# A change to a kernel

A Trainium2 kernel in raw Bass. Each change is traced through the code before it is run; then its result is given, and at the end why.

## The inputs

From the reference program:

~~~python
kernel_name = 'mk_gnn_resnorm_d4_gnn_r8_68a773'
~~~

The reference program's inputs, by name, type and shape:

~~~text
x: float32 [6250, 128]
src: int32 [106250]
dst: int32 [106250]
edge_type_8: int32 [106250]
edge_weight: float32 [106250]
L0_gnn_coef1: float32 [8, 4]
L0_gnn_bases1: float32 [4, 128, 128]
L0_gnn_loopw1: float32 [128, 128]
L0_gnn_bias1: float32 [128]
L0_gnn_coef2: float32 [8, 4]
L0_gnn_bases2: float32 [4, 128, 128]
L0_gnn_loopw2: float32 [128, 128]
L0_gnn_bias2: float32 [128]
L0_gnn_coef3: float32 [8, 4]
L0_gnn_bases3: float32 [4, 128, 128]
L0_gnn_loopw3: float32 [128, 128]
L0_gnn_bias3: float32 [128]
L1_gnn_W: float32 [128, 256]
L1_gnn_b: float32 [128]
L2_gnn_w1: float32 [8, 128, 128]
L2_gnn_sl1: float32 [128, 128]
L2_gnn_b1: float32 [128]
L2_gnn_w2: float32 [8, 128, 128]
L2_gnn_sl2: float32 [128, 128]
L2_gnn_b2: float32 [128]
L3_gnn_W: float32 [128, 256]
L3_gnn_b: float32 [128]
~~~

## The kernel

This version passes the check below. Parts that the changes do not touch are left out, as marked.

~~~python
import concourse.bass as bass
from concourse import mybir
from contextlib import ExitStack
F32 = mybir.dt.float32
BF16 = mybir.dt.bfloat16
U8 = mybir.dt.uint8
I32 = mybir.dt.int32
ALU = mybir.AluOpType
ACT = mybir.ActivationFunctionType
AX = mybir.AxisListType
DVE = mybir.EngineType.DVE
SP = mybir.EngineType.SP
D = 128
N_NODES = 6250
N_EDGES = 106250
N_RELS = 8
N_BASES = 4
WIN = 16
KEYS = WIN * N_RELS
HALF = 8
RING = 2 * HALF
BLOCKS = 8
BLOCK = 104
TILES = BLOCKS * BLOCK
TURNS = TILES // RING
QUAD = 4
QUADS = TURNS // QUAD
CHUNK = 512
SUB = CHUNK // D
CHUNKS = -(-N_NODES // CHUNK)
NP = CHUNKS * CHUNK
# ... lines 32 to 37 left out
MAX_PASSES = -(-N_NODES // WIN)
# ... lines 39 to 43 left out
OCTS = D // SPAN
LOWS = -(-N_NODES // OCTS)
COLS = OCTS * LOWS
PER_OCT = 2675
OCT_SHIFT = 19
assert all(n * PER_OCT >> OCT_SHIFT == n // LOWS for n in range(N_NODES))
WINDOWS = NP // SPAN
LANES = WINDOWS // D
# ... lines 52 to 57 left out
WEIGHTS_FROM = 4
# ... lines 59 to 61 left out
FILLS = WINDOWS // 2
HALVES = FILLS // 4
# ... lines 64 to 67 left out
PIECE = 448
# ... lines 69 to 77 left out
NATURAL = KEYS + LOWS
REL, MEAN = "relational", "mean"
LAYERS = [
    dict(kind=REL, src="x", lin=0, add=("x",), norm=False, fills=None),
    dict(kind=REL, src="h", lin=1, add=("h",), norm=False, fills=(0, 0)),
    dict(kind=REL, src="h", lin=2, add=("h", "x"), norm=True, fills=(0, 1)),
    dict(kind=MEAN, mean=0, weighted=True, norm=True),
    dict(kind=REL, src="x", lin=3, add=(), norm=False, fills=(1, 0)),
    dict(kind=REL, src="h", lin=4, add=("x",), norm=True, fills=(1, 1)),
    dict(kind=MEAN, mean=1, weighted=False, norm=True),
# ... lines 88 to 94 left out
def chunk_loop(eng, step):
    with eng.Fori(0, CHUNKS // 4) as i:
# ... lines 97 to 100 left out
def edge_passes(eng, P, more, before, turn, opened=None, moved=None):
    with eng.If(more > 0):
        with eng.Fori(0, more) as p:
            if opened:
                opened(p)
            with eng.Fori(0, TURNS) as i:
                turn(i, eng.snap(P * (before * TURNS) + p * TURNS + i))
            if moved:
                moved(p)
def edge_chunks(nc, eng, P, more, before, turn, round_end, step, last, lag):
    def rounds(c):
        start = eng.value_load(round_end[0:1, bass.ds(c, 1)], min_val=0, max_val=TURNS)
        end = eng.value_load(round_end[0:1, bass.ds(c + 1, 1)], min_val=0, max_val=TURNS)
        with eng.If(start < end):
            with eng.Fori(0, end - start) as n:
                i = nc.s_assert_within(start + n, min_val=0, max_val=TURNS - 1,
                                       skip_runtime_bounds_check_because="rounds before end, which is TURNS at most")
                turn(i, eng.snap(P * (before * TURNS) + more * TURNS + i))
# ... lines 119 to 121 left out
    with eng.Fori(lag // 2, CHUNKS // 2) as n:
# ... lines 123 to 127 left out
def extra_slices(eng, more_slices, run, after=None):
    with eng.If(more_slices > 0):
        with eng.Fori(0, more_slices) as p:
# ... lines 131 to 133 left out
def is_chunk(c):
    return type(c) is not int or 0 <= c < CHUNKS
def range_of(c):
    return [c in chunks for chunks in RANGE_CHUNKS].index(True)
def blocks_of(c):
    return -(-LAST // D) if type(c) is int and c == CHUNKS - 1 else SUB
# ... lines 140 to 143 left out
def build(nc, x, x_cols, src, src_cols, dst, etype, weight_cols, coefs, bases, loops, rel_ws, mean_ws, biases, mean_biases, out):
    with ExitStack() as ctx:
        def sb(name, shape, dt=F32):
            return ctx.enter_context(nc.sbuf_tensor(name, shape, dt))
# ... lines 148 to 159 left out
        nodes = {"x": xT, "h": hT}
        bulk = sb("bulk", [D, 3 * RING * D + 3 * D * LANES])
        rows_in = bulk[:, 0:RING * D].rearrange("p (s d) -> p s d", d=D)
        onehot = bulk[:, RING * D:2 * RING * D].rearrange("p (s n) -> p s n", n=KEYS)
        sums = bulk[:, 2 * RING * D:3 * RING * D].rearrange("p (h r t v) -> p h r t v", h=2, r=N_RELS, v=WIN)
        scratch = bulk[:, 3 * RING * D:3 * RING * D + 3 * D * LANES]
        a_in = [bulk[:, n * WIDE:(n + 1) * WIDE] for n in range(A_BUFS)]
# ... lines 167 to 175 stand in the diff
                                 .rearrange("p (c e) -> p c e", e=D) for n in range(3))
        lane_hot = scratch[:, 0:STEP_COLS * D // 2].bitcast(BF16).rearrange("p (c n) -> p c n", n=D)
        group_hot = scratch[:, STEP_COLS * D // 2:STEP_COLS * (D + 14) // 2].bitcast(BF16).rearrange("p (c n) -> p c n", n=14)
        srcT_i = sb("srcT_i", [D, TILES + RING], I32)
        low = sb("low", [BLOCK, BLOCKS])
        high = sb("high", [BLOCK, BLOCKS])
# ... lines 182 to 185 left out
        passes = sb("passes", [1, 2], I32)
# ... lines 187 to 199 left out
        above = sb("above", [D, D])
# ... lines 201 to 205 left out
        need = sb("need", [D, 1])
# ... lines 207 to 216 left out
        share = sb("share", [D, BLOCKS_OF])
        lent = sb("lent", [D, 2, D])
        lend_at = sb("lend_at", [1, QUADS * D], I32)
        ident = sb("ident", [128, 128])
        ones = sb("ones", [128, 128])
        iota = sb("iota", [128, NATURAL + D])
# ... lines 223 to 229 stand in the diff
        bias = sb("bias", [D, 5])
        mean_bias = sb("mean_bias", [PARTS, 2 * D])
        bias_part = sb("bias_part", [PARTS, 2 * D], BF16)
        bias_part_f = sb("bias_part_f", [PARTS, PARTS, 2 * D])
        bias_parts = sb("bias_parts", [PARTS, 2 * D], BF16)
        ones_bf = sb("ones_bf", [PARTS, D], BF16)
        coef_row = sb("coef_row", [1, 3 * N_RELS * N_BASES])
        coef = sb("coef", [128, 3, N_RELS, N_BASES])
# ... lines 238 to 255 left out
        weights_in, late_weights_in = sem("weights_in"), sem("late_weights_in")
# ... lines 257 to 274 left out
        steps_in, wgt_in, edges_out, weights_turned, weights_kept, weights_out = (
            sem("steps_in"), sem("wgt_in"), sem("edges_out"), sem("weights_turned"), sem("weights_kept"), sem("weights_out"))
# ... lines 277 to 282 left out
        hots_made, filled, fill_kept = sem("hots_made"), sem("filled"), sem("fill_kept")
# ... lines 284 to 306 left out
        GATHER_PASS = 16 * TURNS
        def count(P, p, layers_before, i):
            return P * (layers_before * TURNS) + p * TURNS + i
        rows_from = [x] + [tables[(l - 1) % 2] for l in range(1, len(LAYERS))]
        def gathers(s):
            return GATHER_PASS - 16 * QUADS if s == RING - 1 else GATHER_PASS
        def apart(eng):
            eng.sem_inc(waits_passed, 1)
        def store(eng, l, c, j):
            eng.wait_ge(rows_ready, c + (l * CHUNKS + 5))
            if 1 < l < len(LAYERS) - 1 and type(c) is int and c == CHUNKS - 1:
# ... lines 318 to 321 left out
            elif type(c) is int and c == CHUNKS - 1:
# ... lines 323 to 326 left out
        def slices_of(eng):
            eng.wait_ge(slices_set, 1)
            return eng.value_load(slices[0:1, 1:2], min_val=0, max_val=MAX_SLICES - 1)
        @block.sync
        def _(sp):
# ... lines 332 to 340 left out
            P = sp.value_load(passes[0:1, 0:1], min_val=1, max_val=MAX_PASSES)
            def fetch(l, n, K):
# ... lines 343 to 345 left out
                for first in range(0, D, LOADED):
                    _, offsets = nc.values_load_multi_w_load_instructions(
                        lend_at[0:1, n * D + first:n * D + first + LOADED], engines=[SP], min_val=0, max_val=(N_NODES - 1) * ROW_BYTES,
                        skip_runtime_bounds_check_because="sources are numbers of nodes")
# ... lines 350 to 360 left out
            def table_part(n):
                def part_of(rows_of, parts, k):
                    return rows_of * k // parts, rows_of * (k + 1) // parts
                first, end = part_of(STEPS + 1, QUADS, n)
                sp.dma_start(edge_rows[first:end, 0:D].bitcast(I32), reaching(src, first, end)).then_inc(edges_out, 16)
                first, end = part_of(WHOLE, QUADS, n)
                sp.dma_start(edge_rows[first:end, D:2 * D].bitcast(I32), reaching(dst, first, end)).then_inc(edges_out, 16)
                if n >= WEIGHTS_FROM:
                    sp.wait_ge(weights_out, 32)
                    first, end = part_of(WHOLE, QUADS - WEIGHTS_FROM, n - WEIGHTS_FROM)
                    sp.dma_start(edge_rows[first:end, 2 * D:3 * D], reaching(weight_flat, first, end)).then_inc(edges_out, 16)
            def lend_passes(l):
                if l:
                    for j in range(2):
# ... lines 375 to 387 stand in the diff
                    apart(sp)
                by_row = matrix.rearrange("(n c) -> n c", c=COLS)
                T = sp.snap(pass_of * A_TILES)
                for r, (a, b) in enumerate(RANGES):
                    for n in range(DST_BLOCKS):
                        t = r * DST_BLOCKS + n
# ... lines 394 to 399 left out
            for l, layer in enumerate(LAYERS):
# ... lines 401 to 404 left out
                if m == 0:
                    more_slices = slices_of(sp)
                for h in range(2):
                    sp.wait_ge(messaged[h], sp.snap(P * (REL_BEFORE[l] * TURNS) + 1))
                    apart(sp)
                def restored():
                    if m == 0:
                        sp.wait_ge(list_turned, (more_slices + 2) * LIST_ROUNDS)
                        apart(sp)
                first = sp.snap((more_slices + 1) * m)
                extra_slices(sp, more_slices,
                             lambda p: load_adjacency(adjacency[2], sp.snap(first + p + 1), sp.snap(first + p)), restored)
                load_adjacency(adjacency[m], first, sp.snap(first + more_slices))
# ... lines 418 to 420 left out
        def _(pool):
# ... lines 422 to 424 left out
            nc.gpsimd.iota(iota[:, 0:KEYS].rearrange("p (r v) -> p r v", v=WIN), [[1, N_RELS], [N_RELS, WIN]],
                           base=0, channel_multiplier=0, allow_small_or_imprecise_dtypes=True).then_inc(consts_set, 1)
            nc.gpsimd.iota(iota[:, KEYS:NATURAL], [[1, LOWS]], base=0, channel_multiplier=0,
# ... lines 428 to 431 left out
            nc.gpsimd.affine_select(out=ident[:, :], in_=ident[:, :], compare_op=ALU.not_equal, fill=1.0, base=0,
# ... lines 433 to 442 left out
            pool.sem_inc(lists_lowered, 1)
            pool.wait_ge(src_in, 16)
            pool.wait_ge(passes_set, 1)
            P = pool.value_load(passes[0:1, 0:1], min_val=1, max_val=MAX_PASSES)
            more = pool.value_load(passes[0:1, 1:2], min_val=0, max_val=MAX_PASSES - 1)
            def gather_lists():
                for g in range(LANES):
                    nc.gpsimd.indirect_dma_start(
                        out=landed_f[:, g, :, :].rearrange("p t e -> p (t e)"), out_offset=None, in_=edge_rows,
                        in_offset=bass.IndirectOffsetOnAxis(ap=at_i[:, g:g + 1], axis=0)).then_inc(lists_in, 16)
            def gather_again(n, built, passed):
                pool.wait_ge(at_set, pool.snap(n + 1))
                apart(pool)
# ... lines 456 to 462 stand in the diff
                pool.wait_ge(a_counted, pool.snap(passed * A_TILES + 4))
                apart(pool)
                gather_lists()
                pool.wait_ge(keys_ready, pool.snap(n + 1))
                apart(pool)
                pool.inc_swdge_sem([lists_in], [16 * LANES], mode="sub")
                pool.sem_inc(lists_lowered, 1)
            for l, layer in enumerate(LAYERS):
                r = REL_BEFORE[l]
                if layer["kind"] == MEAN:
                    m = layer["mean"]
                    if m == 0:
                        more_slices = slices_of(pool)
                    first = pool.snap((more_slices + 1) * m)
                    def restored():
                        if m == 0:
                            gather_again(more_slices + 1, more_slices + 1, more_slices)
                    extra_slices(pool, more_slices, lambda p: gather_again(first + p + 1, first + p + 1, first + p), restored)
                    continue
                rows_of = x if l == 0 else tables[(l - 1) % 2]
                with pool.Fori(0, P) as p:
                    pool.sem_inc(pass_opened, 1)
                    k = pool.snap(count(P, p, r, 0))
# ... lines 486 to 488 left out
                    for i in range(TURNS):
# ... lines 490 to 498 left out
                                ).then_inc(gathered[s], 16)
                    with pool.If(p < more):
                        pool.wait_ge(summed[3], count(P, p, r, TURNS) + 1)
                        apart(pool)
                        for h in range(2):
                            pool.inc_swdge_sem(gathered[HALF * h:HALF * (h + 1)], [gathers(s) for s in range(HALF * h, HALF * (h + 1))],
# ... lines 505 to 512 stand in the diff
            act.sem_inc(evacuated[2], 1)
            act.sem_inc(evacuated[3], 1)
            act.sem_inc(acc_set, 2)
            act.sem_inc(x_kept, 2)
            act.sem_inc(x_rows_kept, 2)
            act.sem_inc(fill_kept, 1)
            for j in range(2):
                act.sem_inc(rows_dma[j], 16)
                act.sem_inc(a_out[j], 16)
# ... lines 522 to 535 left out
               .then_inc(steps_in, 16)
            act.dma_start(next_i[BLOCK - 1:BLOCK, BLOCKS - 1, D - 1:D], dst[TILES * D - 1:TILES * D].rearrange("(o e) -> o e", o=1))\
               .then_inc(steps_in, 16)
            for b in range(2):
                act.wait_ge(turned_in, b + 2)
                act.activation(keyT[:, b * 4 * BLOCK:(b + 1) * 4 * BLOCK], SUM[b][:, 0:4 * BLOCK], ACT.Copy).then_inc(tables_set, 1)
            act.wait_ge(turned_in, 4)
# ... lines 543 to 549 stand in the diff
                act.wait_ge(back_turned, c + (stage * CHUNKS + 5))
                act.activation(xT[:, held(c)], bank[:, 0:blocks_of(c) * D], ACT.Copy).then_inc(x_kept, 1)
            def start_acc(layer, c, j):
                act.wait_ge(acc_lin, c + (REL_BEFORE[LAYERS.index(layer)] * CHUNKS + 1))
                at = cols(c) if layer is LAYERS[0] else held(c)
                act.activation(acc[:, at], LIN[j % 2][:, 0:at.size], ACT.Identity,
                               bias=bias[:, layer["lin"]:layer["lin"] + 1]).then_inc(acc_set, 1)
            def keep_weights():
                act.wait_ge(lanes_set, 3)
                act.dma_start(edge_rows[WHOLE:STEPS + 1, D:2 * D].bitcast(I32), far_i[:, :]).then_inc(edges_out, 16)
                act.dma_start(edge_rows[WHOLE:STEPS + 1, 2 * D:3 * D], ones[0:REACH, :]).then_inc(edges_out, 16)
# ... lines 561 to 571 left out
                for turn_of, (t, first, end) in enumerate(ROUND_GROUPS):
                    act.wait_ge(list_turned, n * LIST_ROUNDS + (turn_of + 1))
                    apart(act)
                    act.activation((low_key, row_key, weight_of)[t][:, first * D:end * D],
                                   DENSE[turn_of % 4][:, 0:(end - first) * D], ACT.Copy).then_inc(list_kept, 1)
            def keep_fill(matrix, H, at, f):
                s = f // 2
# ... lines 579 to 585 stand in the diff
                    act.wait_ge(fill_kept, H * 4 + (f + 2))
                    apart(act)
                    act.dma_start(matrix.rearrange("(w p n) -> p w n", p=D, n=LOWS)[:, bass.ds(at * 8 + 4 * s, 4), :],
                                  staged[s].rearrange("p (w n) -> p w n", w=4)).then_inc(a_out[s], 16)
            def build_again(B):
                with act.Fori(0, HALVES) as at:
                    H = act.snap(B * HALVES + at)
                    for f in range(4):
                        keep_fill(adjacency[2], H, at, f)
            act.wait_ge(passes_set, 1)
            act.wait_ge(round_ends_set, 1)
            P = act.value_load(passes[0:1, 0:1], min_val=1, max_val=MAX_PASSES)
            more = act.value_load(passes[0:1, 1:2], min_val=0, max_val=MAX_PASSES - 1)
            more_slices = None
            for l, layer in enumerate(LAYERS):
                rel = layer["kind"] == REL
                r = REL_BEFORE[l]
                if rel:
# ... lines 604 to 619 left out
                    def evacuate_filling(i, k):
                        m, part_of = layer["fills"]
                        for h in range(2):
                            at = act.snap(i * 2 + (part_of * 2 * TURNS + h))
                            H = act.snap(at + (more_slices + 1) * HALVES) if m else at
                            evacuate_half(h, k, lambda f: keep_fill(adjacency[m], H, at, f))
                            for f in (2, 3):
                                keep_fill(adjacency[m], H, at, f)
# ... lines 628 to 633 stand in the diff
                        keep_lists(act.snap(first + p + 1))
                        build_again(act.snap(first + p + 1))
                    def restored():
                        if m == 0:
                            keep_lists(act.snap(more_slices + 1))
                    extra_slices(act, more_slices, again, restored)
                def buffer_free(c, j, n):
                    act.wait_ge(rows_dma[j], n * 16 + (16 * dma_before(l, j) + 16))
                if not layer["norm"]:
                    def rows_out(c, j, n, end):
                        if l == 0 and type(c) is int and c == 0:
# ... lines 645 to 656 left out
                    edge_passes(act, P, more, r, evacuate)
                    edge_chunks(nc, act, P, more, r, evacuate_filling if layer["fills"] else evacuate, round_end, rows_out,
# ... lines 659 to 694 left out
                if rel:
                    edge_passes(act, P, more, r, evacuate)
                    edge_chunks(nc, act, P, more, r, evacuate_filling, round_end, norm_step, CHUNKS + 3, LAG)
                else:
                    for c in range(CHUNKS + 3):
                        norm_step(c, c % 2, None, None)
        @block.tensor
        def _(pe):
            for q in (1, 3):
                pe.sem_inc(summed[q], 1)
# ... lines 705 to 711 stand in the diff
            pe.sem_inc(back_turned, 4)
            pe.wait_ge(consts_set, 7)
            pe.wait_ge(low_set, 1)
            for b in range(2):
                for c in range(4):
                    nc.tensor.matmul(MSG[b][0:1, c * BLOCK:(c + 1) * BLOCK], low[:, 4 * b + c:4 * b + c + 1],
# ... lines 718 to 728 left out
            nc.tensor.matmul(AGG[:, 0:3 * N_RELS * N_BASES], ones[0:1, :], coef_row[:, :],
                             start=True, stop=True).then_inc(turned_in, 1)
            def back(layer, c, j, end):
# ... lines 732 to 734 left out
                if layer["kind"] == REL:
                    m, part_of = layer["fills"]
                    kept = (TURNS if end is None else end) * 8 + (part_of * 8 * TURNS + 1)
                    pe.wait_ge(fill_kept, pe.snap(kept + (more_slices + 1) * FILLS) if m else kept)
# ... lines 739 to 745 left out
            def own(layer, c, j):
                r = REL_BEFORE[LAYERS.index(layer)]
                pe.wait_ge(acc_set, c + (r * CHUNKS + 1))
                at = cols(c) if layer is LAYERS[0] else held(c)
                nc.tensor.matmul(LIN[j % 2][:, 0:at.size], loop_w[:, layer["lin"], :],
                                 nodes[layer["src"]][:, at], start=True, stop=True).then_inc(acc_lin, 1)
            def turn_lists(n):
                pe.wait_ge(keys_ready, n + 1)
                apart(pe)
                for turn_of, (t, first, end) in enumerate(ROUND_GROUPS):
                    if turn_of >= 4:
                        pe.wait_ge(list_kept, n * LIST_ROUNDS + (turn_of - 3))
                        apart(pe)
                    for g in range(first, end):
                        last = nc.tensor.transpose(DENSE[turn_of % 4][:, (g - first) * D:(g - first + 1) * D],
                                                   landed_f[:, g, t, :], ident[:, :])
# ... lines 762 to 774 stand in the diff
                with pe.Fori(0, HALVES) as at:
                    H = pe.snap(B * HALVES + at)
                    for f in range(4):
                        fill(H, f, weighted)
            def multiply(pass_of, m, between=None):
                T = pe.snap(pass_of * A_TILES)
# ... lines 781 to 817 left out
            P = pe.value_load(passes[0:1, 0:1], min_val=1, max_val=MAX_PASSES)
            more = pe.value_load(passes[0:1, 1:2], min_val=0, max_val=MAX_PASSES - 1)
            more_slices = None
            for l, layer in enumerate(LAYERS):
                rel = layer["kind"] == REL
                r = REL_BEFORE[l]
                if rel:
# ... lines 825 to 835 left out
                            pe.wait_ge(y_kept, CHUNKS * KEPT_BEFORE[l])
                        chunk_loop(pe, lambda c, j, n: own(layer, c, j))
                    if l == 1:
                        turn_lists(0)
                    if layer["lin"] < 3:
                        W = mix_w
# ... lines 842 to 847 stand in the diff
                    def messages_filling(i, k):
                        m, part_of = layer["fills"]
# ... lines 850 to 856 stand in the diff
                        lent_there = pe.snap((k + 1) // QUAD * 16 + 1)
                        for h in range(2):
                            for q in (2 * h, 2 * h + 1):
                                pe.wait_ge(onehot_ready[q], k + 1)
                                pe.wait_ge(evacuated[(q + 2) % 4], k + 1)
                                for t in range(4):
# ... lines 863 to 875 left out
                            for n in range(N_RELS):
                                if between and n == N_RELS // 2:
                                    between(h, 2)
                                last = nc.tensor.matmul(MSG[h][:, 0:HALF * WIN], W[:, n, :],
                                                        sums[:, h, n, :, :].rearrange("p t v -> p (t v)"),
                                                        start=(n == 0), stop=(n == N_RELS - 1))
# ... lines 882 to 884 left out
                else:
# ... lines 886 to 890 left out
                    if m == 0:
                        more_slices = slices_of(pe)
                    first = pe.snap((more_slices + 1) * m)
                def mix_sums(c, j):
                    pe.wait_ge(range_kept, pe.snap((first + more_slices) * PIECES + (RANGES[range_of(c)][1] + 1)))
# ... lines 896 to 899 left out
                    for s in range(blocks_of(c)):
                        nc.tensor.matmul(OWN[:, s * D:(s + 1) * D], ones_bf[:, :], bias_parts[:, m * D:(m + 1) * D],
                                         start=True, stop=False)
                        at = c * CHUNK + s * D
                        nc.tensor.matmul(OWN[:, s * D:(s + 1) * D], xT[:, at:at + D], mean_wT[:, m, 0, :], start=False, stop=True)
                        last = nc.tensor.matmul(LIN[j][:, s * D:(s + 1) * D], acc[:, at:at + D], mean_wT[:, m, 1, :],
# ... lines 906 to 923 left out
                def mark_steps():
# ... lines 925 to 931 left out
                    nc.tensor.matmul(AGG[:, 64:64 + LANES], above[:, :], counts[:, :], start=True, stop=True)
# ... lines 933 to 935 left out
                def rel_step(c, j, n, end):
# ... lines 937 to 940 left out
                    if l == 0 and type(c) is int and c < 2:
# ... lines 942 to 947 left out
                if rel:
                    edge_passes(pe, P, more, r, messages, opened)
                    opened(more)
                    edge_chunks(nc, pe, P, more, r, messages_filling if layer["fills"] else messages, round_end, rel_step,
                                CHUNKS + 3 if layer["norm"] else CHUNKS + 1, LAG if layer["norm"] else SHORT_LAG)
                else:
# ... lines 954 to 957 left out
                    def restored():
                        if m == 0:
                            turn_lists(pe.snap(more_slices + 1))
                    extra_slices(pe, more_slices, again, restored)
                    multiply(pe.snap(first + more_slices), m, mean_step)
# ... lines 963 to 965 left out
        def _(dve):
# ... lines 967 to 971 left out
            dve.sem_inc(added, RING)
            dve.sem_inc(rows_ready, 4)
            dve.sem_inc(a_counted, A_BUFS)
            dve.sem_inc(range_kept, 1)
            dve.sem_inc(degrees_kept, 1)
# ... lines 977 to 992 left out
            for n, more in enumerate((WIN, 0)):
                ins = nc.vector.tensor_scalar(span_i[:, n:n + 1], span_row[:, 0:1], float(more), None, ALU.add)
# ... lines 995 to 998 left out
            nc.vector.tensor_scalar(passes[:, :], span_i[:, :], WIN.bit_length() - 1, None,
# ... lines 1000 to 1004 left out
            nc.vector.scalar_tensor_tensor(type_f[:, :, :].rearrange(flat), dst_f[:, :, :].rearrange(flat), float(N_RELS),
# ... lines 1006 to 1023 left out
            P = dve.value_load(passes[0:1, 0:1], min_val=1, max_val=MAX_PASSES)
            more = dve.value_load(passes[0:1, 1:2], min_val=0, max_val=MAX_PASSES - 1)
            more_slices = None
            for l, layer in enumerate(LAYERS):
                rel = layer["kind"] == REL
                r = REL_BEFORE[l]
                if rel and layer["lin"] < 3:
# ... lines 1031 to 1033 left out
                    for b in range(N_BASES):
                        for e in range(N_RELS):
# ... lines 1036 to 1038 left out
                            else:
                                ins = nc.vector.scalar_tensor_tensor(mix_w[:, e, :], basis[:, n, b, :], by, mix_w[:, e, :],
                                                                     ALU.mult, ALU.add)
                        if b < N_BASES - 1:
                            link(ins)
                    ins.then_inc(part, 1)
                if rel:
# ... lines 1046 to 1052 stand in the diff
                    nc.vector.tensor_copy(ones_bf[:, :], ones[0:PARTS, 0:D]).then_inc(folded, 1)
                    for n in range(PARTS):
                        link(nc.vector.tensor_copy(bias_part[:, :], mean_bias[:, :]))
                        link(nc.vector.tensor_copy(bias_part_f[:, n, :], bias_part[:, :]))
                        link(nc.vector.tensor_tensor(mean_bias[:, :], mean_bias[:, :], bias_part_f[:, n, :], ALU.subtract))
                    link(nc.vector.tensor_scalar(mean_bias[:, :], bias_part_f[:, 0, :], ident[0:PARTS, 0:1], None, ALU.mult))
                    for n in range(1, PARTS):
# ... lines 1060 to 1063 left out
                def onehots(h, i, k):
                    dve.wait_ge(summed[2 * h + 1], k + 1)
                    each = [D, 4, KEYS]
                    for q in (2 * h, 2 * h + 1):
                        nc.vector.tensor_tensor(onehot[:, 4 * q:4 * q + 4, :], IOTA[:, 0:KEYS].unsqueeze(1).broadcast_to(each),
                                                keyT[:, bass.ds(i * RING + 4 * q, 4)].unsqueeze(2).broadcast_to(each),
                                                ALU.is_equal).then_inc(onehot_ready[q], 1)
                def adds(h, i, k):
                    _, starts = nc.values_load_multi_w_load_instructions(
                        window[0:1, bass.ds(i * RING + HALF * h, HALF)], engines=[DVE], min_val=0, max_val=NP - WIN,
                        skip_runtime_bounds_check_because="starts are destinations, held to NP - WIN on the chip")
                    dve.wait_ge(messaged[h], k + 2)
                    for s in range(HALF):
                        dve.wait_ge(added, k * RING + (RING + HALF * h + s))
                        at = bass.ds(starts[s], WIN)
                        nc.vector.tensor_tensor(acc[:, at], MSG[h][:, s * WIN:(s + 1) * WIN], acc[:, at],
                                                ALU.add).then_inc(added, 1)
                def mark_steps():
# ... lines 1082 to 1096 left out
                    nc.vector.tensor_scalar(above[:, :], iota[:, NATURAL:NATURAL + D], lane[:, 0:1], None, ALU.is_gt)\
# ... lines 1098 to 1124 left out
                def key_lists(n):
                    done = dve.snap(n * 4) if type(n) is not int else n * 4
                    if type(n) is not int:
                        dve.wait_ge(lists_lowered, n)
                        apart(dve)
                    dve.wait_ge(lists_in, 16 * LANES if type(n) is int else 2 * 16 * LANES)
                    dve.wait_ge(lanes_set, 2)
                    source, target = landed_i[:, :, 0, :], landed_i[:, :, 1, :]
                    octant = row_key[:, :].bitcast(I32).rearrange("p (g e) -> p g e", e=D)
                    nc.vector.tensor_scalar(octant, source, float(PER_OCT), None, ALU.mult).then_inc(list_step, 1)
                    dve.wait_ge(list_step, done + 1)
                    nc.vector.tensor_scalar(octant, octant, OCT_SHIFT, None, ALU.logical_shift_right).then_inc(list_step, 1)
                    dve.wait_ge(list_step, done + 2)
                    nc.vector.scalar_tensor_tensor(landed_f[:, :, 0, :], octant, -float(LOWS), source, ALU.mult, ALU.add).then_inc(list_step, 1)
                    nc.vector.scalar_tensor_tensor(landed_f[:, :, 1, :], target, float(OCTS), octant, ALU.mult, ALU.add).then_inc(list_step, 1)
# ... lines 1140 to 1150 stand in the diff
                        if weighted:
                            for n in range(2):
                                ins = nc.vector.tensor_scalar(row_hots[f][:, n, :], IOTA[:, NATURAL:NATURAL + D],
                                                              row_key[:, bass.ds(w + n, 1)], weight_of[:, bass.ds(w + n, 1)],
                                                              ALU.is_equal, ALU.mult)
                        else:
                            each = [D, 2, D]
                            ins = nc.vector.tensor_tensor(row_marks[f], IOTA[:, NATURAL:NATURAL + D].unsqueeze(1).broadcast_to(each),
                                                          row_key[:, bass.ds(w, 2)].unsqueeze(2).broadcast_to(each), ALU.is_equal)
                        ins.then_inc(hots_made, 1)
                def build_again(B, weighted):
                    with dve.Fori(0, HALVES) as at:
                        hots(dve.snap(B * HALVES + at), at, weighted)
                def count_in(pass_of, between=None):
                    T = dve.snap(pass_of * A_TILES)
                    for r, (a, b) in enumerate(RANGES):
# ... lines 1167 to 1186 left out
                        for s in range(b - a):
                            at = slice((a + s) * PIECE, (a + s + 1) * PIECE)
                            nc.vector.tensor_tensor(acc[:, at], DENSE[s][:, 0:PIECE], acc[:, at], ALU.add).then_inc(range_kept, 1)
# ... lines 1190 to 1193 left out
                        of = slice(a * PIECE // D, b * PIECE // D)
                        nc.vector.tensor_tensor(degrees[:, of], LIN[0][:, 0:wide // D], degrees[:, of], ALU.add).then_inc(degrees_kept, 1)
                        if between:
                            dve.wait_ge(degrees_kept, dve.snap(pass_of * len(RANGES) + (r + 2)))
                            apart(dve)
                            nc.vector.tensor_scalar(share[:, of], degrees[:, of], 1.0, None, ALU.max).then_inc(share_step, 1)
                            dve.wait_ge(share_step, m * len(RANGES) + r + 1)
                            nc.vector.reciprocal(share[:, of], share[:, of]).then_inc(share_set, 1)
                if rel:
# ... lines 1203 to 1222 stand in the diff
                    def moved(p):
                        nc.vector.tensor_scalar(window[:, :], window[:, :], float(WIN), float(NP - WIN),
                                                ALU.add, ALU.min).then_inc(pass_moved, 1)
                        nc.vector.tensor_scalar(IOTA[:, 0:KEYS], IOTA[:, 0:KEYS], float(KEYS), None, ALU.add)\
                          .then_inc(pass_moved, 1)
                        dve.wait_ge(pass_moved, more * (2 * r) + p * 2 + 2)
                        apart(dve)
                else:
                    m = layer["mean"]
                    if m == 0:
                        more_slices = slices_of(dve)
# ... lines 1234 to 1249 left out
                def columns(c, j, end):
                    dve.wait_ge(added, P * (r * TILES) + more * TILES + end * RING + RING)
                    dve.wait_ge(turned, c + (l * CHUNKS + 1))
                    if not layer["norm"] and not (type(c) is int and c < 2):
                        dve.wait_ge(y_kept, c + (KEPT_BEFORE[l] * CHUNKS - 1))
                    apart(dve)
                    at, new = held(c), y[:, j, 0:blocks_of(c) * D]
                    if not layer["add"]:
                        ins = nc.vector.tensor_scalar(new, acc[:, at], 0.0, None, ALU.max)
                    else:
                        ins = nc.vector.scalar_tensor_tensor(new, acc[:, at], 0.0, nodes[layer["add"][0]][:, at], ALU.max, ALU.add)
                        if len(layer["add"]) == 2:
                            ins.then_inc(part, 1)
                            dve.wait_ge(part, c + 4)
                            ins = nc.vector.tensor_tensor(new, new, nodes[layer["add"][1]][:, at], ALU.add)
# ... lines 1265 to 1292 left out
                def rel_step(c, j, n, end):
                    if is_chunk(c):
                        columns(c, j, end)
                    if l == 0 and type(c) is int and c < 2:
# ... lines 1297 to 1310 left out
                if rel:
# ... lines 1312 to 1314 left out
                    edge_passes(dve, P, more, r, turn, opened, moved)
                    opened(more)
                    edge_chunks(nc, dve, P, more, r, turn_filling if layer["fills"] else turn, round_end,
                                rel_step, CHUNKS + 2 if layer["norm"] else CHUNKS + 1, LAG if layer["norm"] else SHORT_LAG)
                else:
                    first = dve.snap((more_slices + 1) * m)
# ... lines 1321 to 1331 left out
                    def restored():
                        if m == 0:
                            nc.vector.tensor_copy(at_f[:, :], begin[:, :]).then_inc(at_step, 1)
                            dve.wait_ge(at_step, more_slices + 1)
                            apart(dve)
                            nc.vector.tensor_copy(at_i[:, :], at_f[:, :]).then_inc(at_set, 1)
                            key_lists(dve.snap(more_slices + 1))
                            dve.wait_ge(list_kept, more_slices * LIST_ROUNDS + 2 * LIST_ROUNDS)
                            apart(dve)
                    extra_slices(dve, more_slices, again, restored)
                    count_in(dve.snap(first + more_slices), mean_step)
                    for c in range(RANGE_CHUNKS[-1][0] + 1, CHUNKS + 3):
                        mean_step(c)
def kernel(x, src, dst, edge_type_8, edge_weight,
# ... lines 1346 to 1361 left out
    layout = {
# ... lines 1363 to 1372 left out
        "rel_ws": _np.stack([L2_gnn_w1, L2_gnn_w2]).transpose(2, 0, 1, 3),
# ... lines 1374 to 1385 left out
~~~

## The check

Each version is built for the chip and then run in the instruction-level simulator with its race detector on. The run must end, and the outputs must be finite and agree with the reference within bounds. A version can fail by a data race, a semaphore race, a deadlock, NaN or inf, wrong values, a read of memory that it has not written, or a refusal by the build. The simulator fills memory that was never written with NaN and refuses most reads of bytes that still belong to an earlier tile.

## Change 1, to the kernel above

~~~diff
--- before.py
+++ after.py
@@ -167,9 +167,15 @@
         a_sum = bulk[:, A_BUFS * WIDE:(A_BUFS + 1) * WIDE]
         landed_f = scratch.rearrange("p (g t e) -> p g t e", t=3, e=D)
         landed_i = scratch.bitcast(I32).rearrange("p (g t e) -> p g t e", t=3, e=D)
-        low_hots = [scratch[:, f * 2 * LOWS:(f + 1) * 2 * LOWS].rearrange("p (w n) -> p w n", w=2) for f in range(4)]
-        row_hots = [scratch[:, 8 * LOWS + f * 2 * D:8 * LOWS + (f + 1) * 2 * D].rearrange("p (w n) -> p w n", w=2) for f in range(4)]
-        low_marks, row_marks = ([hot.rearrange("p w n -> p (w n)").bitcast(BF16)[:, 0:2 * n].rearrange("p (w n) -> p w n", w=2) for hot in hots]
+        rel_w = sb("rel_w", [D, 2, N_RELS, D])
+        spare = rel_w[:, :, :, :].rearrange("p n r d -> p (n r d)")
+        kept_from = 8 * LOWS + 8 * D + 8 * LOWS
+        def pairs(at, first, n, many):
+            return [at[:, first + f * 2 * n:first + (f + 1) * 2 * n].rearrange("p (w n) -> p w n", w=2) for f in range(many)]
+        low_hots = pairs(scratch, 0, LOWS, 4) + pairs(spare, 0, LOWS, 4)
+        row_hots = pairs(scratch, 8 * LOWS, D, 4) + pairs(spare, 8 * LOWS, D, 1) + pairs(scratch, kept_from, D, 3)
+        low_marks, row_marks = ([hots[f].rearrange("p w n -> p (w n)").bitcast(BF16)[:, h * 2 * n:(h + 1) * 2 * n]
+                                 .rearrange("p (w n) -> p w n", w=2) for h in range(2) for f in range(4)]
                                 for hots, n in ((low_hots, LOWS), (row_hots, D)))
         staged = [scratch[:, 8 * LOWS + 8 * D + s * 4 * LOWS:8 * LOWS + 8 * D + (s + 1) * 4 * LOWS] for s in range(2)]
         dst_i, type_i, next_i = (scratch[0:BLOCK, n * BLOCKS * D:(n + 1) * BLOCKS * D].bitcast(I32)
@@ -223,7 +229,6 @@
         eps = sb("eps", [128, 1])
         lane = sb("lane", [128, 1])
         basis = sb("basis", [D, 3, N_BASES, D])
-        rel_w = sb("rel_w", [D, 2, N_RELS, D])
         mix_w = sb("mix_w", [D, N_RELS, D])
         loop_w = sb("loop_w", [D, 5, D])
         mean_wT = sb("mean_wT", [D, 2, 2, D])
@@ -375,13 +380,22 @@
                         sp.wait_ge(rows_dma[j], 16 * dma_before(l, j) + 16)
                 else:
                     sp.wait_ge(lend_set, 1)
-                with sp.Fori(0, P) as p:
+                def lend_pass(p, laying):
                     K = sp.snap(P * (REL_BEFORE[l] * QUADS) + p * QUADS)
                     for n in range(QUADS):
                         fetch(l, n, sp.snap(K + n))
                         place(n, sp.snap(K + n))
-                        if l == 0:
+                        if laying:
                             table_part(n)
+                if l:
+                    with sp.Fori(0, P) as p:
+                        lend_pass(p, False)
+                    return
+                more = sp.value_load(passes[0:1, 1:2], min_val=0, max_val=MAX_PASSES - 1)
+                with sp.If(more > 0):
+                    with sp.Fori(0, more) as p:
+                        lend_pass(p, False)
+                lend_pass(more, True)
             def load_adjacency(matrix, B, pass_of):
                 for s in range(2):
                     sp.wait_ge(a_out[s], sp.snap(B * (16 * HALVES) + (16 * HALVES + 16)))
@@ -456,7 +470,7 @@
                 for s in range(2):
                     pool.wait_ge(a_out[s], pool.snap(built * (16 * HALVES) + 16))
                     apart(pool)
-                pool.wait_ge(filled, pool.snap(built * FILLS + 4))
+                pool.wait_ge(filled, pool.snap(built * FILLS + 8))
                 apart(pool)
                 pool.wait_ge(a_multiplied, pool.snap(passed * A_TILES + 4))
                 apart(pool)
@@ -505,8 +519,7 @@
                                                mode="sub")
                 if l == 0:
                     pool.wait_ge(at_set, 1)
-                    pool.wait_ge(edges_out, pool.snap(P * (16 * (3 * QUADS - WEIGHTS_FROM)) + 32))
-                    apart(pool)
+                    pool.wait_ge(edges_out, 16 * (3 * QUADS - WEIGHTS_FROM) + 32)
                     gather_lists()
         @block.scalar
         def _(act):
@@ -543,7 +556,6 @@
             act.activation(coef[:, :, :, :].rearrange("p n r b -> p (n r b)"), AGG[:, 0:3 * N_RELS * N_BASES],
                            ACT.Copy).then_inc(tables_set, 1)
             act.wait_ge(weights_in, 16 * 4)
-            act.dma_start(rel_w[:, :, :, :], rel_ws).then_inc(late_weights_in, 16)
             act.dma_start(mean_wT[:, :, :, :], mean_ws).then_inc(late_weights_in, 16)
             act.dma_start(mean_bias[:, :], mean_biases.partition_broadcast(PARTS)).then_inc(late_weights_in, 16)
             def keep_x(stage, c, bank):
@@ -579,7 +591,7 @@
                 if f % 2 == 0:
                     act.wait_ge(a_out[s], H * 16 + 16)
                     apart(act)
-                act.wait_ge(filled, H * 4 + (f + 5))
+                act.wait_ge(filled, H * 4 + (f + 9))
                 apart(act)
                 act.activation(staged[s][:, f % 2 * 2 * LOWS:(f % 2 + 1) * 2 * LOWS], AGG[:, 0:2 * LOWS], ACT.Copy).then_inc(fill_kept, 1)
                 if f % 2:
@@ -628,6 +640,7 @@
                 else:
                     m = layer["mean"]
                     if m == 0:
+                        act.dma_start(rel_w[:, :, :, :], rel_ws).then_inc(late_weights_in, 16)
                         more_slices = slices_of(act)
                     first = act.snap((more_slices + 1) * m)
                     def again(p):
@@ -705,7 +718,7 @@
             pe.sem_inc(lent_placed, 1)
             for h in range(2):
                 pe.sem_inc(messaged[h], 1)
-            pe.sem_inc(filled, 4)
+            pe.sem_inc(filled, 8)
             pe.sem_inc(a_multiplied, A_BUFS)
             pe.sem_inc(degrees_turned, 1)
             pe.sem_inc(turned, 2)
@@ -762,13 +775,14 @@
                     last.then_inc(list_turned, 1)
                 pe.wait_ge(list_kept, n * LIST_ROUNDS + LIST_ROUNDS)
                 apart(pe)
-            def fill(H, f, weighted):
+            def fill(H, f, weighted, h=0):
                 pe.wait_ge(hots_made, H * 4 + (f + 1))
                 apart(pe)
                 pe.wait_ge(fill_kept, H * 4 + (f + 1))
                 apart(pe)
                 for w in range(2):
-                    row, of = (row_hots[f], low_hots[f]) if weighted else (row_marks[f], low_marks[f])
+                    b = h * 4 + f
+                    row, of = (row_hots[b], low_hots[b]) if weighted else (row_marks[b], low_marks[b])
                     last = nc.tensor.matmul(AGG[:, w * LOWS:(w + 1) * LOWS], row[:, w, :], of[:, w, :], start=True, stop=True)
                 last.then_inc(filled, 1)
             def build_again(B, weighted):
@@ -842,6 +856,7 @@
                         pe.wait_ge(part, layer["lin"] + 1)
                     else:
                         W = rel_w[:, layer["lin"] - 3, :, :]
+                        pe.wait_ge(late_weights_in, 48)
                     def opened(p):
                         pe.wait_ge(pass_opened, P * r + p + 1)
                         apart(pe)
@@ -850,7 +865,7 @@
                         at = pe.snap(i * 2 + part_of * 2 * TURNS)
                         first = pe.snap(at + (more_slices + 1) * HALVES) if m else at
                         def between(h, f):
-                            fill(first + h, f, m == 0)
+                            fill(first + h, f, m == 0, h)
                         messages(i, k, between)
                     def messages(i, k, between=None):
                         gathers_there = pe.snap((i * 3 + 2) // QUAD * 16 + (gathers(RING - 1) * r + 16))
@@ -1046,7 +1061,7 @@
                     link(nc.vector.tensor_copy(IOTA[:, 0:NATURAL + D], iota[:, :]))
                     link(nc.vector.tensor_copy(window[:, :], first_window[:, :]))
                 if l == 1:
-                    dve.wait_ge(late_weights_in, 48)
+                    dve.wait_ge(late_weights_in, 32)
                     for n in range(2):
                         ins = nc.vector.tensor_tensor(mean_wT[:, n, 0, :], mean_wT[:, n, 0, :], ident[:, :], ALU.add)
                     ins.then_inc(folded, 1)
@@ -1140,11 +1155,11 @@
                     dve.wait_ge(list_step, done + 4)
                     nc.vector.tensor_tensor(landed_f[:, :, 1, :], landed_f[:, :, 1, :],
                                             window_key[:, :].unsqueeze(2).broadcast_to([D, LANES, D]), ALU.subtract).then_inc(keys_ready, 1)
-                def hots(H, at, weighted):
+                def hots(H, at, weighted, h=None):
                     for f in range(4):
-                        dve.wait_ge(filled, H * 4 + (f + 1))
+                        dve.wait_ge(filled, H * 4 + (f + (5 if h is None else 1)))
                         apart(dve)
-                        w = at * 8 + 2 * f
+                        w, f = at * 8 + 2 * f, (h or 0) * 4 + f
                         each = [D, 2, LOWS]
                         nc.vector.tensor_tensor(low_hots[f] if weighted else low_marks[f], IOTA[:, KEYS:NATURAL].unsqueeze(1).broadcast_to(each),
                                                 low_key[:, bass.ds(w, 2)].unsqueeze(2).broadcast_to(each), ALU.is_equal)
@@ -1203,20 +1218,23 @@
                     def fill_at(i, h):
                         of, part_of = layer["fills"]
                         at = dve.snap(i * 2 + (part_of * 2 * TURNS + h))
-                        hots(dve.snap(at + (more_slices + 1) * HALVES) if of else at, at, of == 0)
+                        hots(dve.snap(at + (more_slices + 1) * HALVES) if of else at, at, of == 0, h)
                     def opened(p):
                         onehots(0, 0, dve.snap(count(P, p, r, 0)))
+                        if layer["fills"] and p is more:
+                            fill_at(0, 0)
                         dve.wait_ge(acc_set, 2 + CHUNKS * (r + 1))
                     def turn(i, k, filling=False):
-                        if filling:
-                            fill_at(i, 0)
                         onehots(1, i, k)
-                        adds(0, i, k)
                         if filling:
                             fill_at(i, 1)
+                        adds(0, i, k)
                         with dve.If(i < TURNS - 1):
-                            onehots(0, nc.s_assert_within(i + 1, min_val=1, max_val=TURNS - 1,
-                                                          skip_runtime_bounds_check_because="the condition above"), k + 1)
+                            following = nc.s_assert_within(i + 1, min_val=1, max_val=TURNS - 1,
+                                                           skip_runtime_bounds_check_because="the condition above")
+                            onehots(0, following, k + 1)
+                            if filling:
+                                fill_at(following, 0)
                         adds(1, i, k)
                     def turn_filling(i, k):
                         turn(i, k, True)
~~~

### Trace

1. The hunks, in order.
 - `rel_w` is allocated earlier and aliased as `spare`. `low_hots`, `row_hots`, `low_marks` and `row_marks` grow from 4 to 8 entries.
 - SP: layer 0 calls `table_part` only in the last pass.
 - Pool: the `filled` wait becomes +8, and the `edges_out` wait becomes a constant without `apart`.
 - ACT: the `rel_w` load moves to the first MEAN layer, and the `filled` wait becomes f + 9.
 - PE: `filled` is seeded with 8, `fill` takes `h`, and a wait for `late_weights_in` 48 is added.
 - DVE: the `late_weights_in` wait becomes 32, `hots` takes `h`, and fills move into `opened` and ahead of `adds`.

2. Extents. 2^19 / 2675 gives LOWS = 196, so OCTS = 32 and SPAN = 4. CHUNKS = 13, NP = 6656, WINDOWS = 1664, LANES = 13, FILLS = 832, HALVES = 208, TURNS = 52. `scratch` holds 3·128·13 = 4992 floats. `staged` covers 2592 to 4160. `kept_from` = 1568 + 1024 + 1568 = 4160, and three row pairs of 256 end at 4928, inside 4992. `spare` holds 2·8·128 = 2048 floats: low pairs fill 0 to 1568 and one row pair ends at 1824. Nothing overlaps, and SBUF does not grow.

3. Marks. Entry h·4+f is bf16 half h of `hots[f]` with f < 4. A low pair has 392 floats, or 784 bf16, so the halves are 0:392 and 392:784. A row pair splits 256/256. Unweighted fills in layers 4 and 5 therefore stay in `scratch` and never touch `rel_w`, which then holds real weights.

4. Does the `filled` arithmetic protect each buffer? Let F = 4H + f. Filling layers use buffer (H mod 2)·4 + f, since `at` = 2i + 104·part_of + h and every offset is even. Rewriting needs fill F−8 done, so n ≥ F−7 and the semaphore, seeded with 8, is at least F+1. That is `H * 4 + (f + 1)`. With `h` None only buffers 0 to 3 are used, so fill F−4 is needed and the value is F+5, which is printed. ACT needs fill F itself: 8 + F + 1 = F+9, printed. Pool needs all `built` builds: 832·built + 8, printed.

5. Could a switch between the two schemes leave a stale reader? After `build_again` the last fills sit in buffers 0 to 3, while the next filling layer waits only for F−8. Between them lies the rest of the MEAN layer: `load_adjacency` waits for the full `a_out`, which follows `filled` and `fill_kept`, and DVE then adds results of PE's multiplications. The old readers are ordered before. In the other direction, F+5 is stricter than needed.

6. Order of production on DVE. `opened(more)` makes H = 0. Turn 0 makes H = 1, then H = 2 under the If. Turn 25 makes 51 and 52. Turn 51 makes 103 and skips the If. `hots_made` rises by four per half in ascending order, as PE's wait `H * 4 + (f + 1)` expects. In `opened(p)` of extra passes `p is more` is false, so nothing is made there. In `opened(more)` it is the same Python object, so the fill is emitted exactly once.

7. Is there a cycle? In turn i, `fill_at(i, 1)` waits for the fills of H = 2i−1. PE does those in turn i−1 with hots made in that turn, and DVE has already passed `adds(1, i-1)`. `fill_at(i+1, 0)` waits for the fills of H = 2i. Their hots came from the previous turn (for i = 0, from `opened`) and `adds(0, i)` has passed; they need only `fill_kept` from ACT, whose printed waits are on `filled`, `a_out` and its own `fill_kept`. Neither needs `adds(1, i)`. The exact places of fills 0, 1 and 3 inside `messages` are left out, but each is called with its own h. No cycle shows.

8. Can the fill in `opened`, now before the `acc_set` wait, overwrite landed lists that PE still transposes in layer 1? PE runs `own` in full before `turn_lists(0)`, and `own` waits for `acc_set` from ACT, so ACT must run `start_acc` before it can finish keeping lists. The `acc_set` wait therefore never covered the lists. The old `turn` and `hots`, fully printed, hold no list wait either. Whatever wait protects the passing kernel must precede `edge_passes`, in left-out lines, and so also precedes `opened`. The move loses no protection.

9. `scratch` at layer 4: `a_in` buffers may reach into it. DVE has finished its MEAN steps, which consume PE results issued after those reads, and the Trainium skill (TensorE) states that MATMULs complete in program order. The early fill is behind them.

10. `rel_w` as a shared buffer. Weighted fills in layers 1 and 2 write `spare` before anyone reads it, and earlier W is `mix_w`. ACT issues the real load in layer 3 after its last `keep_fill` waited for `filled` F+9, so PE's last read of `spare` is complete, and DVE's write came before it. `again` with m = 0 uses buffers 0 to 3, in `scratch` only. PE waits for 48 = 3·16 before reading W in layers 4 and 5.

11. `late_weights_in` at 32: can the third DMA help meet it? It is issued after layer 2 on ACT, which needed DVE's layer 1 hots, made after that wait. Only the `mean_wT` and `mean_bias` loads can supply 32.

12. SP and `edges_out`. TURNS = 52 and QUADS = 13. The last pass yields 13 + 13 + 9 = 35 DMAs, or 560, and ACT adds 32; Pool waits for 16·35 + 32 = 592. All must land, as the Trainium skill (DMA) asks for the full increment. With `more` = 0 the loop is skipped and `lend_pass(more, True)` starts at K = 0; otherwise K = 13·more. Lending indices match the old sequence.

13. One builder question: `fill_at(0, 0)` calls `dve.snap` on a plain integer (0 or 104). `key_lists` guards a snap by type, which raises some doubt, but no printed line says that an integer is refused. The later uses, `wait_ge` and `bass.ds`, take integers elsewhere.

14. Weighing. No count, extent or ordering fails on the printed lines. The riskiest new access is the hots written into `rel_w`'s bytes followed by the late weight load, closed by ACT's `filled` wait at f + 9 and PE's wait for 48. The remaining doubt is the integer snap and the unseen list wait. The forecast is a pass.

Verdict before the run: it passes the check (chance of passing: 82 in 100).

### Result

The version passed the check. It also gave the right result on a Trainium2 chip.

## Why change 1 passed

A near version was refused by the build:

~~~text
AssertionError: ran out of SBUF while allocating tensor y (dt.float32[128, 2, 512]); need 4096B, have 832B (base=228512, top=229344)
  line 1389, in kernel: build(nc, *operands, out)
  line 242, in build: y = sb("y", [D, 2, CHUNK])
  line 147, in sb: return ctx.enter_context(nc.sbuf_tensor(name, shape, dt))
~~~

From that version to this one (the hunks that bear on the fault; 2 others are left out):

~~~diff
--- before.py
+++ after.py
@@ -168,9 +168,13 @@
         landed_f = scratch.rearrange("p (g t e) -> p g t e", t=3, e=D)
         landed_i = scratch.bitcast(I32).rearrange("p (g t e) -> p g t e", t=3, e=D)
-        more_hots = sb("more_hots", [D, 8 * (LOWS + D)])
-        low_hots, row_hots = ([at[:, first + f * 2 * n:first + (f + 1) * 2 * n].rearrange("p (w n) -> p w n", w=2)
-                               for at in (scratch, more_hots) for f in range(4)]
-                              for first, n in ((0, LOWS), (8 * LOWS, D)))
-        low_marks, row_marks = ([hot.rearrange("p w n -> p (w n)").bitcast(BF16)[:, 0:2 * n].rearrange("p (w n) -> p w n", w=2) for hot in hots]
+        rel_w = sb("rel_w", [D, 2, N_RELS, D])
+        spare = rel_w[:, :, :, :].rearrange("p n r d -> p (n r d)")
+        kept_from = 8 * LOWS + 8 * D + 8 * LOWS
+        def pairs(at, first, n, many):
+            return [at[:, first + f * 2 * n:first + (f + 1) * 2 * n].rearrange("p (w n) -> p w n", w=2) for f in range(many)]
+        low_hots = pairs(scratch, 0, LOWS, 4) + pairs(spare, 0, LOWS, 4)
+        row_hots = pairs(scratch, 8 * LOWS, D, 4) + pairs(spare, 8 * LOWS, D, 1) + pairs(scratch, kept_from, D, 3)
+        low_marks, row_marks = ([hots[f].rearrange("p w n -> p (w n)").bitcast(BF16)[:, h * 2 * n:(h + 1) * 2 * n]
+                                 .rearrange("p (w n) -> p w n", w=2) for h in range(2) for f in range(4)]
                                 for hots, n in ((low_hots, LOWS), (row_hots, D)))
         staged = [scratch[:, 8 * LOWS + 8 * D + s * 4 * LOWS:8 * LOWS + 8 * D + (s + 1) * 4 * LOWS] for s in range(2)]
@@ -226,5 +230,4 @@
         lane = sb("lane", [128, 1])
         basis = sb("basis", [D, 3, N_BASES, D])
-        rel_w = sb("rel_w", [D, 2, N_RELS, D])
         mix_w = sb("mix_w", [D, N_RELS, D])
         loop_w = sb("loop_w", [D, 5, D])
@@ -546,5 +557,4 @@
                            ACT.Copy).then_inc(tables_set, 1)
             act.wait_ge(weights_in, 16 * 4)
-            act.dma_start(rel_w[:, :, :, :], rel_ws).then_inc(late_weights_in, 16)
             act.dma_start(mean_wT[:, :, :, :], mean_ws).then_inc(late_weights_in, 16)
             act.dma_start(mean_bias[:, :], mean_biases.partition_broadcast(PARTS)).then_inc(late_weights_in, 16)
@@ -631,4 +641,5 @@
                     m = layer["mean"]
                     if m == 0:
+                        act.dma_start(rel_w[:, :, :, :], rel_ws).then_inc(late_weights_in, 16)
                         more_slices = slices_of(act)
                     first = act.snap((more_slices + 1) * m)
@@ -846,4 +857,5 @@
                     else:
                         W = rel_w[:, layer["lin"] - 3, :, :]
+                        pe.wait_ge(late_weights_in, 48)
                     def opened(p):
                         pe.wait_ge(pass_opened, P * r + p + 1)
@@ -1050,5 +1062,5 @@
                     link(nc.vector.tensor_copy(window[:, :], first_window[:, :]))
                 if l == 1:
-                    dve.wait_ge(late_weights_in, 48)
+                    dve.wait_ge(late_weights_in, 32)
                     for n in range(2):
                         ins = nc.vector.tensor_tensor(mean_wT[:, n, 0, :], mean_wT[:, n, 0, :], ident[:, :], ALU.add)
~~~

The easiest place to break is the reuse of `rel_w`. Layers 1 and 2 write weighted hots into `spare`, which is the same bytes. The last pair ends at 1568 + 256 = 1824 of 2048 floats.

ACT now issues the `rel_ws` load only in the first mean layer. By then its last `keep_fill` has passed `act.wait_ge(filled, H * 4 + (f + 9))`. Eight of that is the seed, so PE's fill F has completed and nothing still reads `spare`. PE reads the real weights only after `pe.wait_ge(late_weights_in, 48)`, three loads of 16. The unweighted marks of layers 4 and 5 lie in two bf16 halves of the first four pairs, in `scratch`.

The near version shows what the alias prevents. It took `more_hots`, 8 · (196 + 128) = 2592 floats, or 10368 bytes per partition, on top of `rel_w`. The build then stopped at `y`: "need 4096B, have 832B", 3264 bytes short. Dropping `more_hots` adds the room back, and this version builds. The deciding rule, that every SBUF tensor must fit below the top of 229344, comes from the message. The Trainium skill (SBUF) gives 224 KiB, 229376 bytes, as active.

The trace in hindsight. The forecast was right. Steps 2, 3 and 10 decided it: the extents, the marks kept out of `rel_w`, and the late load behind `filled` F+9 with PE's wait for 48. Step 4 carries the slot counts. 

Recounted: 4160 + 768 = 4928 of 4992, F−7+8 = F+1, F−3+8 = F+5, and 16·35 + 32 = 592.

The pass settles step 13, as the build took the snap of a plain integer. Step 8 rested on left-out lines for the wait that guards the lists, and steps 5, 7 and 9 lean on unprinted parts of the mean steps, `messages` and the evacuation. The chip's right result agrees with them but orders nothing by itself. Step 2 noted only that SBUF does not grow, without weighing how little was free.

To carry over. When extra slots for a double buffer are placed in a weight tensor's bytes because SBUF is nearly full, check three things: the slots' extents, that the weight load is issued after the last reader of the slots has completed, and that the weights' reader waits for that load's full count.
